# A change to a kernel

A Trainium2 kernel in raw Bass. Each change is traced through the code before it is run; then its result is given, and at the end why.

## The inputs

From the reference program:

~~~python
kernel_name = 'mk_adaln_ffn_d2_seqx_r4_0ea196'
~~~

The reference program's inputs, by name, type and shape:

~~~text
x: float32 [8, 512, 256]
itok_B_0_8: int32 [8]
itok_B_0_7: int32 [8]
L0_cond_W1: float32 [10, 256, 64]
L0_cond_b1: float32 [10, 64]
L0_cond_W2: float32 [10, 64, 256]
L0_cond_b2: float32 [10, 256]
L0_cond_gamma: float32 [10, 256]
L0_cond_beta: float32 [10, 256]
L0_ffn_W1: float32 [1024, 256]
L0_ffn_b1: float32 [1024]
L0_ffn_W2: float32 [256, 1024]
L0_ffn_b2: float32 [256]
L1_cond_weight: float32 [8, 256, 256]
L1_cond_bias: float32 [8, 256]
L1_ffn_w1: float32 [1024, 256]
L1_ffn_conv_w: float32 [1024, 1, 3]
L1_ffn_conv_b: float32 [1024]
L1_ffn_w2: float32 [256, 1024]
~~~

## The kernel

This version passes the check below. Parts that the changes do not touch are left out, as marked.

~~~python
from contextlib import ExitStack
import numpy as np
import concourse.bass as bass
from concourse import mybir
ALU = mybir.AluOpType
ACT = mybir.ActivationFunctionType
AX_X = mybir.AxisListType.X
F32 = mybir.dt.float32
F16 = mybir.dt.float16
BF16 = mybir.dt.bfloat16
I32 = mybir.dt.int32
P = 128
OFFSET = 1536.0
ROUND = float(3 << 22) + 0x6600
QMAX = 127.0
QEPS = 1e-5
LN_EPS = 1e-5
def build_program(nc, t):
    B, S, D = t["x"].shape
    H = t["w1a"].shape[1]
    A = t["cw1"].shape[2]
    L = t["cw1"].shape[0]
    NS = t["cwl1"].shape[0]
    KD = D // P
    KH = H // P
    TB = S // P
    PAIRS = B * TB // 2
    NW = float(H * D)
    assert TB == 4 and KD == 2 and KH == 8 and S == 512 and A == 64 and B % 2 == 0
    with ExitStack() as ctx:
        def sb(name, shape, dt=F32):
            return ctx.enter_context(nc.sbuf_tensor(name, shape, dt))
        def sem(name):
            return ctx.enter_context(nc.semaphore(name))
        def sems(name, n):
            return [sem(f"{name}{k}") for k in range(n)]
        def wait(eng, s, n):
            if isinstance(n, int) and n <= 0:
                return
            eng.wait_ge(s, n)
        psum = ctx.enter_context(nc.psum_tensor("banks", [P, 8, 512], F32))
        def bank(k, n=1):
            return psum[:, k, :] if n == 1 else psum[:, k:k + n, :]
        def bank16(k, dt):
            return psum[:, k, :].bitcast(dt)
        id32 = sb("id32", [P, P])
        id16 = sb("id16", [P, P], F16)
        idb = sb("idb", [P, P], BF16)
        ones = sb("ones", [P, P])
        nhalf = sb("nhalf", [P, 2])
        mask9 = sb("mask9", [9, 3])
        ids_sb = sb("ids_sb", [1, 2 * B], I32)
        raw_all = sb("raw_all", [P, 4, KD * H])
        raw = [raw_all[:, n, :] for n in range(4)]
        tern = [sb(f"tern{n}", [P, KD * H], BF16) for n in range(4)]
        wsum = sb("wsum", [P, 4])
        ws = sb("ws", [P, 4])
        thr = sb("thr", [P, 4])
        nthr = sb("nthr", [P, 4])
        iws = sb("iws", [P, 4])
        bias9b = sb("bias9b", [9, H], BF16)
        b2f = sb("b2f", [P, D])
        taps = sb("taps", [P, KH, 3])
        convb = sb("convb", [P, KH])
        w_up0 = tern[0][:, :].rearrange("p (k h) -> p k h", k=KD)
# ... lines 66 to 84 left out
        sz = sb("sz", [P, 2])
        qsz = [sb(f"qsz{k}", [P, 2]) for k in range(2)]
        dqz = [sb(f"dqz{k}", [P, 2]) for k in range(2)]
# ... lines 88 to 96 left out
        am1 = [sb(f"am1_{k}", [P, 1]) for k in range(2)]
        s1 = [sb(f"s1_{k}", [P, 1]) for k in range(2)]
        qs1 = [sb(f"qs1_{k}", [P, 1]) for k in range(2)]
        dq1 = [[sb(f"dq1_{r}_{k}", [P, 1]) for k in range(2)] for r in range(2)]
        r1 = [sb(f"r1_{k}", [P, H]) for k in range(2)]
        q1T = [sb(f"q1T{k}", [P, KH, P], BF16) for k in range(2)]
        xb = sb("xb", [P, PAIRS, 2, D])
        lowb = r1[0][:, :].bitcast(BF16)
        junk = r1[1][:, :].bitcast(BF16)
        x1 = [sb(f"x1_{k}", [P, 2, D]) for k in range(2)]
        BANK_AD, BANK_DN, BANK_QT, BANK_UP, BANK_T1 = 0, 1, 2, 3, 7
        s_const = sem("s_const")
        s_ident = sem("s_ident")
        s_hone = sem("s_hone")
        s_raw = sems("s_raw", 4)
        s_wsum = sem("s_wsum")
        s_wtot = sem("s_wtot")
        s_wsc = sem("s_wsc")
        s_low = sem("s_low")
        s_tern = sems("s_tern", 4)
        s_b9 = sem("s_b9")
        s_b9ready = sem("s_b9ready")
        s_ids = sem("s_ids")
        s_ldT = sem("s_ldT")
        s_ldx = sem("s_ldx")
# ... lines 122 to 136 left out
        s_dqz = sem("s_dqz")
# ... lines 138 to 144 left out
        s_am1 = sems("s_am1", 2)
        s_s1 = sems("s_s1", 2)
        s_qs1 = sems("s_qs1", 2)
# ... lines 148 to 153 left out
        s_st1 = sems("s_st1", 2)
        s_dq1 = sems("s_dq1", 2)
        scratch = nc.dram_tensor("x_after_layer0", (B, P, TB, D), F32, kind="Internal").ap()
        xb_flat = xb[:, :, :, :].rearrange("p n a d -> p (n a d)")
        x2 = [sb(f"x2_{k}", [P, TB, D]) for k in range(2)]
        wl1 = [sb(f"wl1_{k}", [P, KD, D]) for k in range(2)]
        bl1 = [sb(f"bl1_{k}", [P, D]) for k in range(2)]
# ... lines 161 to 165 left out
        dqy = sb("dqy", [P, TB])
        ry = xb_flat[:, KH * S + TB * D:KH * S + 2 * TB * D].rearrange("p (t d) -> p t d", t=TB)
        yT = [sb(f"yT{k}", [P, KD, S], BF16) for k in range(2)]
        bias9 = [x[0:9].rearrange("p t d -> p (t d)") for x in (x2[0][:, :, :], x2[1][:, :, :])]
        part9 = [x[0:9, :, :].rearrange("p k d -> p (k d)").bitcast(BF16) for x in wl1]
        dqb = [sb(f"dqb{k}", [P, S]) for k in range(2)]
        up2 = xb_flat[:, 0:KH * S].rearrange("p (f s) -> p f s", f=KH)
        conv = [raw_all[:, 2 * k:2 * k + 2, :].rearrange("p a (f s) -> p (a f) s", s=S) for k in range(2)]
# ... lines 174 to 176 left out
        qs2 = [sb(f"qs2_{k}", [P, 1]) for k in range(2)]
        dq2 = [sb(f"dq2_{k}", [P, 1]) for k in range(TB)]
        xr = [sb(f"xr{k}", [P, TB, D]) for k in range(2)]
        bias9 += [x[0:9, :, :].rearrange("p t d -> p (t d)") for x in xr]
        tap2 = [sb(f"tap2_{k}", [P, 2, S]) for k in range(2)]
        o2 = [sb(f"o2_{k}", [P, D]) for k in range(2)]
        BANK_X, BANK_Y, BANK_U, BANK_C, BANK_T2, BANK_D2 = 0, 2, 3, 5, 7, 1
        KT = KH // 2
# ... lines 185 to 218 left out
        def in_slot(i, sp, lag, n):
            k = sp - lag
            if isinstance(i, int) and not 0 <= 2 * i + k < n:
                return None
            return 2 * i + k, k % 2, i + (k - k % 2) // 2
        def item(ap, n):
            return ap[bass.ds(n, 1)].squeeze(0)
        def run(slot, slot2, eng, between=None):
            slot(0, 0)
            if between:
                between()
            for k in range(1, 4):
                slot(k // 2, k % 2)
            with eng.Fori(2, B) as i:
                slot(i, 0)
                slot(i, 1)
            slot(B, 0)
            slot(B, 1)
            slot2(0, 0)
            slot(B + 1, 0)
            for k in range(1, 4):
                slot2(k // 2, k % 2)
            with eng.Fori(2, B // 2) as i:
                slot2(i, 0)
                slot2(i, 1)
            for k in range(B, B + 3):
                slot2(k // 2, k % 2)
# ... lines 246 to 252 left out
        def _(sp):
# ... lines 254 to 276 left out
            def slot(i, sp_):
                if not isinstance(i, int) or 0 <= i < B - 1:
                    if sp_ == 0:
                        load_adapter_in(i + 1)
                    else:
                        load_tokens(i + 1, 2 * i + 2)
                if (c := in_slot(i, sp_, 3, PAIRS)):
                    n, par, h = c
                    sp.wait_ge(s_x1[1], n + 1)
                    sp.dma_start(item(scratch, h)[:, 2 * par:2 * par + 2, :], x1[par][:, :, :]) \
                        .then_inc(s_st1[par], 16)
# ... lines 288 to 303 left out
            def slot2(i, sp_):
                if (a := in_slot(i, sp_, -1, B)):
                    load2(a)
                if (c := in_slot(i, sp_, 3, B)):
                    store2(c, 1)
                    store2(c, 2)
                    store2(c, 3)
                if (c := in_slot(i, sp_, 1, B)):
                    b, par, h = c
                    wait(sp, p_o[TB - 1], b - 1)
                    sp.dma_start(xr[par][:, :, :], item(scratch, b)).then_inc(p_ldr[par], 16)
                if (c := in_slot(i, sp_, 2, B)):
                    store2(c, 0)
# ... lines 317 to 326 left out
            load2((0, 0, 0))
            slot(B, 0)
            slot(B, 1)
            slot2(0, 0)
            slot(B + 1, 0)
            slot2(0, 1)
            slot2(1, 0)
            slot2(1, 1)
# ... lines 335 to 342 left out
        def _(act):
            names = ["w1a", "w2a", "w1b", "w2b"]
            act.dma_start(id32[:, :], t["ident"]).then_inc(s_const, 16)
            act.dma_start(mask9[:, :], t["mask9"]).then_inc(s_const, 16)
            act.dma_start(bias9[0][:, :], t["b1a"].to_broadcast([9, H])).then_inc(s_const, 16)
            act.dma_start(b2f[:, :], t["b2a"].to_broadcast([P, D])).then_inc(s_const, 16)
            act.dma_start(taps[:, :, :], t["taps"].rearrange("(k p) j -> p k j", p=P)).then_inc(s_const, 16)
            act.dma_start(convb[:, :], t["convb"]).then_inc(s_const, 16)
            for n in range(4):
                act.dma_start(raw[n].rearrange("p (k h) -> p k h", k=[KD, KH][n % 2]),
                              t[names[n]].rearrange("(k p) h -> p k h", p=P)).then_inc(s_raw[n], 16)
            for n in range(4):
                act.wait_ge(s_raw[n], 16)
                if n:
                    act.wait_ge(s_wsum, n)
                act.activation(junk, raw[n], ACT.Abs, accum_out=wsum[:, n:n + 1]).then_inc(s_wsum, 1)
            def slot(i, sp):
                a1, a2, b_, c_ = (in_slot(i, sp, lag, PAIRS) for lag in range(4))
                if a1 and sp == 0:
                    n, par, h = a1
                    act.wait_ge(s_hmm, h + 1)
                    act.wait_ge(s_ldT, 48 * (h + 1))
                    wait(act, s_admm, n)
                    act.activation(hT[0:A, :], bank(BANK_AD)[0:A, :], ACT.Relu, bias=cb1[:, 0:1]) \
                        .then_inc(s_relu, 1)
                if b_:
                    gelu(b_, 0)
                if c_:
                    untranspose(c_, 0)
                if a2:
                    n, par, h = a2
                    act.wait_ge(s_qsz, n + 1)
                    wait(act, s_zT, n)
                    for k in range(2):
                        ins = act.activation(rz[:, k, :], z[par][:, k, :], ACT.Copy, scale=qsz[par][:, k:k + 1],
                                             bias=ROUND)
                    ins.then_inc(s_rz, 1)
                if b_:
                    gelu(b_, 1)
                if c_:
                    untranspose(c_, 1)
                if a2:
                    act.wait_ge(s_zT, n + 1)
                    wait(act, s_up[1], n - 1)
                    act.activation(qT[par][:, :, :, :].rearrange("p a k c -> p (a k c)"),
                                   bank16(BANK_QT, F16)[:, 0:512], ACT.Copy, bias=-OFFSET)
                    act.activation(qcT[par][:, :, :].rearrange("p a c -> p (a c)"),
                                   bank16(BANK_QT, BF16)[0:9, 512:768], ACT.Copy).then_inc(s_qT, 1)
# ... lines 391 to 400 left out
                wait(act, s_dn[k], n)
                act.activation(q1T[k][:, :, :].rearrange("p k c -> p (k c)"),
                               bank16(BANK_T1, F16)[:, :], ACT.Copy, bias=-OFFSET).then_inc(s_q1T[k], 1)
            def slot2(i, sp):
                a_, b_, c_, d_ = (in_slot(i, sp, lag, B) for lag in range(4))
                def lead(k):
                    b, par, h = a_
                    act.wait_ge(p_xT[k], b + 1)
                    wait(act, p_lin[k], b)
                    act.activation(x2T[:, 2 * k:2 * k + 2, :, :].rearrange("p a k c -> p (a k c)"),
                                   bank(BANK_X), ACT.Copy).then_inc(p_xTe[k], 1)
# ... lines 412 to 433 left out
                def silu(k):
                    b, par, h = c_
                    act.wait_ge(p_cT[k], b + 1)
                    wait(act, p_r2[(k + 2) % TB], b + 1 if k >= 2 else b)
                    act.activation(g2[k % 2][:, :], bank(BANK_C, 2), ACT.Silu).then_inc(p_silu[k], 1)
                def round2(c, k):
                    b, par, h = c
                    act.wait_ge(p_qs2[k], b + 1)
                    wait(act, p_t2[(k + 2) % TB], b + 1 if k >= 2 else b)
                    act.activation(r2[k % 2][:, :], g2[k % 2][:, :], ACT.Copy, scale=qs2[k % 2][:, 0:1],
                                   bias=ROUND).then_inc(p_r2[k], 1)
# ... lines 445 to 447 left out
                    wait(act, p_dn[(k + 2) % TB], b + 1 if k >= 2 else b)
                    act.activation(q2T[k % 2][:, :, :].rearrange("p k c -> p (k c)"),
                                   bank16(BANK_T2, F16)[:, :], ACT.Copy, bias=-OFFSET).then_inc(p_q2T[k], 1)
                for q in range(4):
                    one, two = c_ if q >= 1 else d_, c_ if q >= 2 else d_
                    if a_ and q == 0:
                        lead(0)
# ... lines 455 to 465 left out
                        silu(q)
                    if one and q != 3:
                        round2(one, (q - 1) % TB)
            run(slot, slot2, act)
        @block.gpsimd
        def _(pool):
            def pwait(s, n):
                if isinstance(n, int) and n <= 0:
                    return
                pool.wait_ge(s, n)
                if not isinstance(n, int):
                    pool.nop(nofuse=True)
            pool.memset(ones[:, :], 1.0).then_inc(s_ident, 1)
            pool.memset(nhalf[:, :], -0.5).then_inc(s_ident, 1)
            pool.wait_ge(s_const, 96)
            pool.tensor_copy(id16[:, :], id32[:, :])
            pool.tensor_copy(idb[:, :], id32[:, :]).then_inc(s_ident, 1)
            pool.wait_ge(s_ident, 3)
            def slot(i, sp):
                a1, a2, b_, c_ = (in_slot(i, sp, lag, PAIRS) for lag in range(4))
                if a2:
                    n, par, h = a2
                    wait(pool, s_zT, n)
                    pwait(s_qsz, n + 1)
                    q = qsz[par]
                    pool.tensor_copy(qshi[:, :], q[:, :]).then_inc(s_split[0], 1)
                    pool.wait_ge(s_split[0], n + 1)
                    pool.tensor_tensor(qsr1[:, :], q[:, :], qshi[:, :], ALU.subtract).then_inc(s_split[1], 1)
                    pool.tensor_copy(qc[:, :, 0, :], qshi[:, :].unsqueeze(2).to_broadcast([P, 2, 3]))
                    pwait(s_split[1], n + 1)
                    pool.tensor_copy(qsmid[:, :], qsr1[:, :]).then_inc(s_split[2], 1)
                    pool.wait_ge(s_split[2], n + 1)
                    pool.tensor_tensor(qsr2[:, :], qsr1[:, :], qsmid[:, :], ALU.subtract).then_inc(s_split[3], 1)
                    pool.tensor_copy(qc[:, :, 1, :], qsmid[:, :].unsqueeze(2).to_broadcast([P, 2, 3]))
                    pwait(s_split[3], n + 1)
                    pool.tensor_copy(qc[:, :, 2, :], qsr2[:, :].unsqueeze(2).to_broadcast([P, 2, 3])) \
                        .then_inc(s_qc, 1)
                if b_:
                    round1(b_, 0)
                if a1:
                    n, par, h = a1
                    pwait(s_mv, n + 1)
                    pool.tensor_scalar(vare[:, :], mv[:, :, 1], LN_EPS, 1.0, ALU.add, ALU.mult).then_inc(s_vare, 1)
                    pool.wait_ge(s_vare, n + 1)
                    pool.tensor_tensor(rstd[:, :], vare[:, :], nhalf[:, :], ALU.pow).then_inc(s_rstd, 1)
                    pwait(s_ldx, 16 * (h + 1))
                    pool.tensor_tensor(xb[:, bass.ds(n, 1), :, :].squeeze(1), xtok[:, 2 * par:2 * par + 2, :],
                                       b2f[:, :].unsqueeze(1).to_broadcast([P, 2, D]), ALU.add).then_inc(s_xb, 1)
                if b_:
                    round1(b_, 1)
# ... lines 516 to 518 left out
                pwait(s_qs1[k], n + 1)
                pool.tensor_scalar(r1[k][:, :], g1[k][:, :], qs1[k][:, 0:1], ROUND, ALU.mult, ALU.add) \
                    .then_inc(s_r1[k], 1)
            def slot2(i, sp):
                a_, b_, c_, d_ = (in_slot(i, sp, lag, B) for lag in range(4))
                def round_y(k):
                    b, par, h = a_
                    wait(pool, p_yT, b)
                    pwait(p_qsy, b + 1)
                    for j in (2 * k, 2 * k + 1):
                        ins = pool.tensor_scalar(ry[:, j, :], y[:, j, :], qsy[:, j:j + 1], ROUND, ALU.mult, ALU.add)
                    ins.then_inc(p_ry[k], 1)
                def middle_tap(q):
                    b, par, h = b_
                    c = conv[par]
                    wait(pool, p_cT[TB - 1], b - 1)
                    pwait(p_a[q], b + 1)
                    for f in (2 * q, 2 * q + 1):
                        ins = pool.tensor_scalar(c[:, f, :], up2[:, f, :], taps[:, f, 1:2],
                                                 convb[:, f:f + 1], ALU.mult, ALU.add)
                    ins.then_inc(p_tap[q], 1)
                    pool.wait_ge(p_tap2[q], b + 1)
                    pool.wait_ge(p_tap[q], b + 1)
                    pool.tensor_tensor(c[:, 2 * q:2 * q + 2, 0:S - 1], c[:, 2 * q:2 * q + 2, 0:S - 1],
                                       tap2[q % 2][:, :, 1:S], ALU.add).then_inc(p_sum[q], 1)
                def round2(k):
                    b, par, h = c_
                    wait(pool, p_t2[(k + 2) % TB], b + 1 if k >= 2 else b)
                    pwait(p_qs2[k], b + 1)
                    pool.tensor_scalar(r2[k % 2][:, :], g2[k % 2][:, :], qs2[k % 2][:, 0:1], ROUND,
                                       ALU.mult, ALU.add).then_inc(p_r2[k], 1)
                for q in range(4):
                    if a_ and q == 2:
                        round_y(0)
                        round_y(1)
                    if b_:
                        middle_tap(q)
                    if c_ and q == 3:
                        round2(q - 1)
            run(slot, slot2, pool)
        @block.vector
        def _(dve):
            dve.memset(hT[A:A + 1, :], 1.0).then_inc(s_hone, 1)
            def ternary(n):
                dve.wait_ge(s_wtot, n + 1)
                dve.tensor_scalar(ws[:, n:n + 1], psum[:, BANK_T1, n:n + 1], 1.0 / NW, QEPS, ALU.mult, ALU.max) \
                    .then_inc(s_wsc, 1)
                dve.wait_ge(s_wsc, 2 * n + 1)
                dve.tensor_scalar(thr[:, n:n + 1], ws[:, n:n + 1], 0.5, None, ALU.mult)
                dve.tensor_scalar(nthr[:, n:n + 1], ws[:, n:n + 1], -0.5, None, ALU.mult)
                dve.reciprocal(iws[:, n:n + 1], ws[:, n:n + 1]).then_inc(s_wsc, 1)
                dve.wait_ge(s_wsc, 2 * n + 2)
                dve.wait_ge(s_raw[n], 16)
                dve.tensor_scalar(lowb, raw[n], nthr[:, n:n + 1], None, ALU.is_lt).then_inc(s_low, 1)
                dve.wait_ge(s_low, n + 1)
                dve.scalar_tensor_tensor(out=tern[n][:, :], in0=raw[n], scalar=thr[:, n:n + 1],
                                         in1=lowb, op0=ALU.is_gt, op1=ALU.subtract).then_inc(s_tern[n], 1)
            def bias_parts():
                n = [0]
                def done(ins):
                    n[0] += 1
                    ins.then_inc(s_b9, 1)
                    dve.wait_ge(s_b9, n[0])
                dve.wait_ge(s_const, 96)
                full, rest, part, rest2 = bias9
                hi, mid = part9
                out9 = bias9b[:, :]
                done(dve.tensor_scalar(part, full, iws[0:9, 0:1], None, ALU.mult))
                done(dve.tensor_copy(hi, part))
                done(dve.tensor_tensor(rest, part, hi, ALU.subtract))
                done(dve.tensor_copy(mid, rest))
                done(dve.tensor_tensor(rest2, rest, mid, ALU.subtract))
                done(dve.tensor_scalar(full, hi, mask9[:, 0:1], None, ALU.mult))
                done(dve.scalar_tensor_tensor(out=part, in0=mid, scalar=mask9[:, 1:2], in1=full,
                                              op0=ALU.mult, op1=ALU.add))
                dve.scalar_tensor_tensor(out=out9, in0=rest2, scalar=mask9[:, 2:3], in1=part,
                                         op0=ALU.mult, op1=ALU.add).then_inc(s_b9ready, 1)
            def quant_scale(am, s, qs, sem_am, sem_s, sem_qs, n):
                dve.wait_ge(sem_am, n)
                dve.tensor_scalar(s, am, QEPS, 1.0 / QMAX, ALU.max, ALU.mult).then_inc(sem_s, 1)
                dve.wait_ge(sem_s, n)
                dve.reciprocal(qs, s).then_inc(sem_qs, 1)
            def slot(i, sp):
                a1, a2, b_, c_ = (in_slot(i, sp, lag, PAIRS) for lag in range(4))
                if b_:
                    absmax1(b_, 0)
                if a1:
                    n, par, h = a1
                    dve.wait_ge(s_admm, n + 1)
                    dve.wait_ge(s_ldx, 16 * (h + 1))
                    dve.tensor_tensor(xx[:, :, :], xtok[:, 2 * par:2 * par + 2, :],
                                      bank(BANK_AD).rearrange("p (a d) -> p a d", a=2), ALU.add).then_inc(s_xx, 1)
                    dve.wait_ge(s_xx, n + 1)
                    dve.bn_stats(stats[:, 0, :], xx[:, 0, :])
                    dve.bn_stats(stats[:, 1, :], xx[:, 1, :]).then_inc(s_stats, 1)
                    dve.wait_ge(s_stats, n + 1)
                    dve.nop(nofuse=True)
                    dve.bn_aggr(mv[:, 0, :], stats[:, 0, :])
                    dve.bn_aggr(mv[:, 1, :], stats[:, 1, :]).then_inc(s_mv, 1)
                if c_:
                    final1(c_, 0)
                if b_:
                    absmax1(b_, 1)
                if a1:
                    dve.wait_ge(s_mv, n + 1)
                    dve.wait_ge(s_ldgb, 32 * (h + 1))
                    for k in range(2):
                        ins = dve.scalar_tensor_tensor(out=zg[:, k, :], in0=xx[:, k, :], scalar=mv[:, k, 0:1],
                                                       in1=gam[:, :], op0=ALU.subtract, op1=ALU.mult)
                    ins.then_inc(s_zg, 1)
                    dve.wait_ge(s_zg, n + 1)
                    dve.wait_ge(s_rstd, n + 1)
                    wait(dve, s_rz, n - 1)
                    for k in range(2):
                        ins = dve.scalar_tensor_tensor(out=z[par][:, k, :], in0=zg[:, k, :],
                                                       scalar=rstd[:, k:k + 1], in1=bet[:, :],
                                                       op0=ALU.mult, op1=ALU.add)
                    ins.then_inc(s_z, 1)
                if c_:
                    final1(c_, 1)
                if a1:
                    dve.wait_ge(s_z, n + 1)
                    dve.tensor_reduce(amz[:, :], z[par][:, :, :], AX_X, ALU.max, apply_absolute_value=True) \
                        .then_inc(s_amz, 1)
                    wait(dve, s_qc, n - 1)
                    wait(dve, s_gelu[1], n - 1)
                    quant_scale(amz[:, :], sz[:, :], qsz[par][:, :], s_amz, s_sz, s_qsz, n + 1)
                    dve.tensor_scalar(dqz[par][:, :], sz[:, :], ws[:, 0:1], None, ALU.mult).then_inc(s_dqz, 1)
            def absmax1(b_, k):
                n, par, h = b_
                dve.wait_ge(s_gelu[k], n + 1)
                dve.tensor_reduce(am1[k][:, :], g1[k][:, :], AX_X, ALU.max, apply_absolute_value=True) \
                    .then_inc(s_am1[k], 1)
                wait(dve, s_r1[k], n)
                quant_scale(am1[k][:, :], s1[k][:, :], qs1[k][:, :], s_am1[k], s_s1[k], s_qs1[k], n + 1)
                dve.tensor_scalar(dq1[par][k][:, :], s1[k][:, :], ws[:, 1:2], None, ALU.mult) \
                    .then_inc(s_dq1[k], 1)
            def final1(c_, k):
                n, par, h = c_
                dve.wait_ge(s_dn[k], n + 1)
                dve.wait_ge(s_xb, n + 1)
                wait(dve, s_st1[par], 16 * h)
                dve.wait_ge(s_dq1[k], n + 1)
                dve.scalar_tensor_tensor(out=x1[par][:, k, :], in0=bank(BANK_DN)[:, k * D:(k + 1) * D],
                                         scalar=dq1[par][k][:, 0:1], in1=xb[:, bass.ds(n, 1), k, :].squeeze(1),
                                         op0=ALU.mult, op1=ALU.add).then_inc(s_x1[k], 1)
            def slot2(i, sp):
                a_, b_, c_, d_ = (in_slot(i, sp, lag, B) for lag in range(4))
                def linear(k):
                    b, par, h = a_
                    dve.wait_ge(p_lin[k], b + 1)
                    dve.wait_ge(p_ldw[par], 32 * (h + 1))
                    wait(dve, p_ry[k], b)
                    dve.tensor_tensor(y[:, 2 * k:2 * k + 2, :], bank(BANK_Y).rearrange("p (a d) -> p a d", a=2),
                                      bl1[par][:, :].unsqueeze(1).to_broadcast([P, 2, D]), ALU.add) \
                        .then_inc(p_y[k], 1)
# ... lines 675 to 682 left out
                def dequant(q):
                    b, par, h = b_
                    dve.wait_ge(p_up[q], b + 1)
                    dve.wait_ge(p_bce, b + 1)
                    dve.tensor_tensor(up2[:, 2 * q:2 * q + 2, :], bank(BANK_U, 2),
                                      dqb[par][:, :].unsqueeze(1).to_broadcast([P, 2, S]), ALU.mult) \
                        .then_inc(p_a[q], 1)
# ... lines 690 to 716 left out
                    dve.scalar_tensor_tensor(out=o2[k % 2][:, :], in0=bank(BANK_D2)[:, (k % 2) * D:(k % 2 + 1) * D],
                                             scalar=dq2[k][:, 0:1], in1=xr[par][:, k, :],
                                             op0=ALU.mult, op1=ALU.add).then_inc(p_o[k], 1)
                for q in range(4):
                    if b_:
                        dequant(q)
                    one, three = c_ if q >= 1 else d_, c_ if q >= 3 else d_
# ... lines 724 to 732 left out
                    if a_ and q == 1:
                        linear(1)
                        scale_y()
            def other_weights():
                ternary(2)
                ternary(3)
            ternary(0)
            bias_parts()
            ternary(1)
            run(slot, slot2, dve, other_weights)
        @block.tensor
        def _(pe):
            pe.wait_ge(s_ident, 3)
            def weight_total(n):
                pe.wait_ge(s_wsum, n + 1)
                wait(pe, s_wsc, 2 * n - 1)
                pe.matmul(psum[:, BANK_T1, n:n + 1], ones[:, :], wsum[:, n:n + 1], start=True, stop=True) \
                    .then_inc(s_wtot, 1)
# ... lines 751 to 810 left out
            def slot(i, sp):
                a1, a2, b_, c_ = (in_slot(i, sp, lag, PAIRS) for lag in range(4))
                if a1 and sp == 0:
                    adapter_in(a1)
                if b_:
                    if isinstance(i, int) and (i, sp) == (1, 0):
                        pe.wait_ge(s_tern[0], 1)
                        pe.wait_ge(s_b9ready, 1)
                    up1(b_, 0)
                if c_:
                    if isinstance(i, int) and (i, sp) == (1, 1):
                        pe.wait_ge(s_tern[1], 1)
                        pe.wait_ge(s_wsc, 7)
                    transpose1(c_, 0)
                if a1:
                    adapter_out(a1)
                if b_:
                    up1(b_, 1)
                if c_:
                    down1(c_, 0)
                    transpose1(c_, 1)
                if a2:
                    transpose_z(a2)
                if c_:
                    down1(c_, 1)
            def other_totals():
                weight_total(2)
                weight_total(3)
            def slot2(i, sp):
                a_, b_, c_, d_ = (in_slot(i, sp, lag, B) for lag in range(4))
                def transpose_x(k):
                    b, par, h = a_
# ... lines 843 to 853 left out
                def linear(k):
                    b, par, h = a_
                    pe.wait_ge(p_xTe[k], b + 1)
                    pe.wait_ge(p_ldw[par], 32 * (h + 1))
                    if k == 0:
                        wait(pe, p_yTe, b)
                    else:
                        pe.wait_ge(p_y[0], b + 1)
                    for a in range(2):
                        for j in range(KD):
                            ins = pe.matmul(bank(BANK_Y)[:, a * D:(a + 1) * D], x2T[:, 2 * k + a, j, :],
                                            wl1[par][:, j, :], start=(j == 0), stop=(j == KD - 1))
                    ins.then_inc(p_lin[k], 1)
# ... lines 867 to 929 left out
                        ins = pe.matmul(bank(BANK_D2)[:, (k % 2) * D:(k % 2 + 1) * D], q2T[k % 2][:, f, :],
                                        w_dn1[:, f, :], start=(f == 0), stop=(f == KH - 1))
                    ins.then_inc(p_dn[k], 1)
                if isinstance(i, int) and (i, sp) == (0, 0):
                    pe.wait_ge(s_xx, PAIRS)
                    pe.wait_ge(s_qT, PAIRS)
                    pe.wait_ge(s_tern[3], 1)
                if isinstance(i, int) and (i, sp) == (0, 1):
                    pe.wait_ge(s_x1[1], PAIRS)
                for q in range(4):
                    two = c_ if q >= 2 else d_
                    coming = b_ if q < 3 else a_
                    if a_ and q == 0:
# ... lines 943 to 958 left out
                    if coming and q:
                        if isinstance(i, int) and (i, sp, q) == (0, 0, 3):
                            pe.wait_ge(s_gelu[1], PAIRS)
                        up(coming, (q + 1) % TB)
                    if two:
                        down2(two, (q - 2) % TB)
            weight_total(0)
            weight_total(1)
            pe.wait_ge(s_hone, 1)
            run(slot, slot2, pe, other_totals)
def kernel(x, itok_B_0_8, itok_B_0_7, L0_cond_W1, L0_cond_b1, L0_cond_W2, L0_cond_b2, L0_cond_gamma,
           L0_cond_beta, L0_ffn_W1, L0_ffn_b1, L0_ffn_W2, L0_ffn_b2, L1_cond_weight, L1_cond_bias,
           L1_ffn_w1, L1_ffn_conv_w, L1_ffn_conv_b, L1_ffn_w2):
    import concourse.bacc as bacc
    from concourse.bass_utils import run_bass_kernel_spmd
    def lay(a):
        return np.ascontiguousarray(a)
    x = np.asarray(x)
    B, S, D = x.shape
    arrays = {
# ... lines 979 to 986 left out
        "gamma": lay(L0_cond_gamma),
        "beta": lay(L0_cond_beta),
        "w1a": lay(np.asarray(L0_ffn_W1).T),
        "b1a": lay(np.asarray(L0_ffn_b1)[None, :]),
        "w2a": lay(np.asarray(L0_ffn_W2).T),
        "b2a": lay(np.asarray(L0_ffn_b2)[None, :]),
        "cwl1": lay(np.asarray(L1_cond_weight).transpose(0, 2, 1)),
# ... lines 994 to 996 left out
        "convb": lay(np.asarray(L1_ffn_conv_b).reshape(-1, P).T),
        "w2b": lay(np.asarray(L1_ffn_w2).T),
        "ident": np.eye(P, dtype=np.float32),
        "mask9": lay(np.tile(np.eye(3, dtype=np.float32), (3, 1))),
    }
    nc = bacc.Bacc("TRN2", target_bir_lowering=False, num_devices=1)
    t = {}
    for name, a in arrays.items():
        t[name] = nc.dram_tensor(f"in_{name}", a.shape, mybir.dt.from_np(a.dtype), kind="ExternalInput").ap()
    t["out"] = nc.dram_tensor("out_y", (B, S, D), F32, kind="ExternalOutput").ap()
# ... lines 1007 to 1010 left out
~~~

## The check

Each version is built for the chip and then run in the instruction-level simulator with its race detector on. The run must end, and the outputs must be finite and agree with the reference within bounds. A version can fail by a data race, a semaphore race, a deadlock, NaN or inf, wrong values, a read of memory that it has not written, or a refusal by the build. The simulator fills memory that was never written with NaN and refuses most reads of bytes that still belong to an earlier tile. The race detector takes semaphore waits and drains, with what follows from them, as order. Queue order serves between TensorE's matmuls and transposes, except in the row-tile case below; on another engine it does not order a compute instruction's write after an earlier compute instruction's read, whatever the distance. It also counts as data races, when nothing orders them, two engines on one PSUM bank and 32-partition quadrant, reads included; two matmuls from different row tiles of one tiling mode into one bank and quadrant; and two Pool instructions in which different Q7 cores both read or both write the same 16 partitions, the cores being counted from each operand's start partition. A wait on an engine's compute instruction covers its earlier compute instructions. Most reads of SBUF or PSUM bytes last written under another tensor's name are refused, padding included.

## Change 1, to the kernel above

~~~diff
--- before.py
+++ after.py
@@ -48,7 +48,6 @@
         idb = sb("idb", [P, P], BF16)
         ones = sb("ones", [P, P])
         nhalf = sb("nhalf", [P, 2])
-        mask9 = sb("mask9", [9, 3])
         ids_sb = sb("ids_sb", [1, 2 * B], I32)
         raw_all = sb("raw_all", [P, 4, KD * H])
         raw = [raw_all[:, n, :] for n in range(4)]
@@ -59,6 +58,9 @@
         nthr = sb("nthr", [P, 4])
         iws = sb("iws", [P, 4])
         bias9b = sb("bias9b", [9, H], BF16)
+        b1c = sb("b1c", [P, KH])
+        b1rest = [sb(f"b1rest{k}", [P, KH]) for k in range(3)]
+        b1parts = sb("b1parts", [P, 3, KH], BF16)
         b2f = sb("b2f", [P, D])
         taps = sb("taps", [P, KH, 3])
         convb = sb("convb", [P, KH])
@@ -101,7 +103,7 @@
         r1 = [sb(f"r1_{k}", [P, H]) for k in range(2)]
         q1T = [sb(f"q1T{k}", [P, KH, P], BF16) for k in range(2)]
         xb = sb("xb", [P, PAIRS, 2, D])
-        lowb = r1[0][:, :].bitcast(BF16)
+        lowb = xb[:, 0:2, :, :].rearrange("p n a d -> p (n a d)").bitcast(BF16)
         junk = r1[1][:, :].bitcast(BF16)
         x1 = [sb(f"x1_{k}", [P, 2, D]) for k in range(2)]
         BANK_AD, BANK_DN, BANK_QT, BANK_UP, BANK_T1 = 0, 1, 2, 3, 7
@@ -114,8 +116,9 @@
         s_wsc = sem("s_wsc")
         s_low = sem("s_low")
         s_tern = sems("s_tern", 4)
+        s_b1 = sem("s_b1")
+        s_b1dram = sem("s_b1dram")
         s_b9 = sem("s_b9")
-        s_b9ready = sem("s_b9ready")
         s_ids = sem("s_ids")
         s_ldT = sem("s_ldT")
         s_ldx = sem("s_ldx")
@@ -154,6 +157,7 @@
         s_st1 = sems("s_st1", 2)
         s_dq1 = sems("s_dq1", 2)
         scratch = nc.dram_tensor("x_after_layer0", (B, P, TB, D), F32, kind="Internal").ap()
+        b1_scratch = nc.dram_tensor("b1_parts", (3, P, KH), BF16, kind="Internal").ap()
         xb_flat = xb[:, :, :, :].rearrange("p n a d -> p (n a d)")
         x2 = [sb(f"x2_{k}", [P, TB, D]) for k in range(2)]
         wl1 = [sb(f"wl1_{k}", [P, KD, D]) for k in range(2)]
@@ -166,8 +170,6 @@
         dqy = sb("dqy", [P, TB])
         ry = xb_flat[:, KH * S + TB * D:KH * S + 2 * TB * D].rearrange("p (t d) -> p t d", t=TB)
         yT = [sb(f"yT{k}", [P, KD, S], BF16) for k in range(2)]
-        bias9 = [x[0:9].rearrange("p t d -> p (t d)") for x in (x2[0][:, :, :], x2[1][:, :, :])]
-        part9 = [x[0:9, :, :].rearrange("p k d -> p (k d)").bitcast(BF16) for x in wl1]
         dqb = [sb(f"dqb{k}", [P, S]) for k in range(2)]
         up2 = xb_flat[:, 0:KH * S].rearrange("p (f s) -> p f s", f=KH)
         conv = [raw_all[:, 2 * k:2 * k + 2, :].rearrange("p a (f s) -> p (a f) s", s=S) for k in range(2)]
@@ -177,7 +179,6 @@
         qs2 = [sb(f"qs2_{k}", [P, 1]) for k in range(2)]
         dq2 = [sb(f"dq2_{k}", [P, 1]) for k in range(TB)]
         xr = [sb(f"xr{k}", [P, TB, D]) for k in range(2)]
-        bias9 += [x[0:9, :, :].rearrange("p t d -> p (t d)") for x in xr]
         tap2 = [sb(f"tap2_{k}", [P, 2, S]) for k in range(2)]
         o2 = [sb(f"o2_{k}", [P, D]) for k in range(2)]
         BANK_X, BANK_Y, BANK_U, BANK_C, BANK_T2, BANK_D2 = 0, 2, 3, 5, 7, 1
@@ -223,19 +224,20 @@
             return 2 * i + k, k % 2, i + (k - k % 2) // 2
         def item(ap, n):
             return ap[bass.ds(n, 1)].squeeze(0)
-        def run(slot, slot2, eng, between=None):
-            slot(0, 0)
-            if between:
-                between()
-            for k in range(1, 4):
+        def run(slot, slot2, eng, after=()):
+            for k in range(4):
                 slot(k // 2, k % 2)
+                if k in after:
+                    after[k]()
             with eng.Fori(2, B) as i:
                 slot(i, 0)
                 slot(i, 1)
-            slot(B, 0)
-            slot(B, 1)
-            slot2(0, 0)
-            slot(B + 1, 0)
+            for k in range(3):
+                slot(B + k // 2, k % 2)
+                if 2 * B + k in after:
+                    after[2 * B + k]()
+                slot2(0, 0, (k,))
+            slot2(0, 0, (3,))
             for k in range(1, 4):
                 slot2(k // 2, k % 2)
             with eng.Fori(2, B // 2) as i:
@@ -327,8 +329,8 @@
             load2((0, 0, 0))
             slot(B, 0)
             slot(B, 1)
+            slot(B + 1, 0)
             slot2(0, 0)
-            slot(B + 1, 0)
             slot2(0, 1)
             slot2(1, 0)
             slot2(1, 1)
@@ -343,19 +345,26 @@
         def _(act):
             names = ["w1a", "w2a", "w1b", "w2b"]
             act.dma_start(id32[:, :], t["ident"]).then_inc(s_const, 16)
-            act.dma_start(mask9[:, :], t["mask9"]).then_inc(s_const, 16)
-            act.dma_start(bias9[0][:, :], t["b1a"].to_broadcast([9, H])).then_inc(s_const, 16)
+            act.dma_start(b1c[:, :], t["b1a"]).then_inc(s_const, 16)
             act.dma_start(b2f[:, :], t["b2a"].to_broadcast([P, D])).then_inc(s_const, 16)
             act.dma_start(taps[:, :, :], t["taps"].rearrange("(k p) j -> p k j", p=P)).then_inc(s_const, 16)
             act.dma_start(convb[:, :], t["convb"]).then_inc(s_const, 16)
             for n in range(4):
                 act.dma_start(raw[n].rearrange("p (k h) -> p k h", k=[KD, KH][n % 2]),
                               t[names[n]].rearrange("(k p) h -> p k h", p=P)).then_inc(s_raw[n], 16)
-            for n in range(4):
-                act.wait_ge(s_raw[n], 16)
-                if n:
-                    act.wait_ge(s_wsum, n)
-                act.activation(junk, raw[n], ACT.Abs, accum_out=wsum[:, n:n + 1]).then_inc(s_wsum, 1)
+            def sums(first):
+                for n in (first, first + 1):
+                    act.wait_ge(s_raw[n], 16)
+                    if n:
+                        act.wait_ge(s_wsum, n)
+                    act.activation(junk, raw[n], ACT.Abs, accum_out=wsum[:, n:n + 1]).then_inc(s_wsum, 1)
+            def bias_rows():
+                act.wait_ge(s_b1, 6)
+                act.dma_start(b1_scratch.rearrange("j p k -> p j k"), b1parts[:, :, :]).then_inc(s_b1dram, 16)
+                act.wait_ge(s_b1dram, 16)
+                for i in range(3):
+                    act.dma_start(bias9b[3 * i:3 * i + 3, :], b1_scratch.rearrange("j p k -> j (p k)")) \
+                        .then_inc(s_b9, 16)
             def slot(i, sp):
                 a1, a2, b_, c_ = (in_slot(i, sp, lag, PAIRS) for lag in range(4))
                 if a1 and sp == 0:
@@ -401,7 +410,7 @@
                 wait(act, s_dn[k], n)
                 act.activation(q1T[k][:, :, :].rearrange("p k c -> p (k c)"),
                                bank16(BANK_T1, F16)[:, :], ACT.Copy, bias=-OFFSET).then_inc(s_q1T[k], 1)
-            def slot2(i, sp):
+            def slot2(i, sp, quarters=(0, 1, 2, 3)):
                 a_, b_, c_, d_ = (in_slot(i, sp, lag, B) for lag in range(4))
                 def lead(k):
                     b, par, h = a_
@@ -448,7 +457,7 @@
                     wait(act, p_dn[(k + 2) % TB], b + 1 if k >= 2 else b)
                     act.activation(q2T[k % 2][:, :, :].rearrange("p k c -> p (k c)"),
                                    bank16(BANK_T2, F16)[:, :], ACT.Copy, bias=-OFFSET).then_inc(p_q2T[k], 1)
-                for q in range(4):
+                for q in quarters:
                     one, two = c_ if q >= 1 else d_, c_ if q >= 2 else d_
                     if a_ and q == 0:
                         lead(0)
@@ -466,7 +475,11 @@
                         silu(q)
                     if one and q != 3:
                         round2(one, (q - 1) % TB)
-            run(slot, slot2, act)
+            def first_sums():
+                sums(0)
+                sums(2)
+                bias_rows()
+            run(slot, slot2, act, {0: first_sums})
         @block.gpsimd
         def _(pool):
             def pwait(s, n):
@@ -477,7 +490,7 @@
                     pool.nop(nofuse=True)
             pool.memset(ones[:, :], 1.0).then_inc(s_ident, 1)
             pool.memset(nhalf[:, :], -0.5).then_inc(s_ident, 1)
-            pool.wait_ge(s_const, 96)
+            pool.wait_ge(s_const, 80)
             pool.tensor_copy(id16[:, :], id32[:, :])
             pool.tensor_copy(idb[:, :], id32[:, :]).then_inc(s_ident, 1)
             pool.wait_ge(s_ident, 3)
@@ -519,7 +532,7 @@
                 pwait(s_qs1[k], n + 1)
                 pool.tensor_scalar(r1[k][:, :], g1[k][:, :], qs1[k][:, 0:1], ROUND, ALU.mult, ALU.add) \
                     .then_inc(s_r1[k], 1)
-            def slot2(i, sp):
+            def slot2(i, sp, quarters=(0, 1, 2, 3)):
                 a_, b_, c_, d_ = (in_slot(i, sp, lag, B) for lag in range(4))
                 def round_y(k):
                     b, par, h = a_
@@ -547,7 +560,7 @@
                     pwait(p_qs2[k], b + 1)
                     pool.tensor_scalar(r2[k % 2][:, :], g2[k % 2][:, :], qs2[k % 2][:, 0:1], ROUND,
                                        ALU.mult, ALU.add).then_inc(p_r2[k], 1)
-                for q in range(4):
+                for q in quarters:
                     if a_ and q == 2:
                         round_y(0)
                         round_y(1)
@@ -559,7 +572,7 @@
         @block.vector
         def _(dve):
             dve.memset(hT[A:A + 1, :], 1.0).then_inc(s_hone, 1)
-            def ternary(n):
+            def weight_scale(n):
                 dve.wait_ge(s_wtot, n + 1)
                 dve.tensor_scalar(ws[:, n:n + 1], psum[:, BANK_T1, n:n + 1], 1.0 / NW, QEPS, ALU.mult, ALU.max) \
                     .then_inc(s_wsc, 1)
@@ -567,6 +580,7 @@
                 dve.tensor_scalar(thr[:, n:n + 1], ws[:, n:n + 1], 0.5, None, ALU.mult)
                 dve.tensor_scalar(nthr[:, n:n + 1], ws[:, n:n + 1], -0.5, None, ALU.mult)
                 dve.reciprocal(iws[:, n:n + 1], ws[:, n:n + 1]).then_inc(s_wsc, 1)
+            def ternary(n):
                 dve.wait_ge(s_wsc, 2 * n + 2)
                 dve.wait_ge(s_raw[n], 16)
                 dve.tensor_scalar(lowb, raw[n], nthr[:, n:n + 1], None, ALU.is_lt).then_inc(s_low, 1)
@@ -577,22 +591,18 @@
                 n = [0]
                 def done(ins):
                     n[0] += 1
-                    ins.then_inc(s_b9, 1)
-                    dve.wait_ge(s_b9, n[0])
-                dve.wait_ge(s_const, 96)
-                full, rest, part, rest2 = bias9
-                hi, mid = part9
-                out9 = bias9b[:, :]
-                done(dve.tensor_scalar(part, full, iws[0:9, 0:1], None, ALU.mult))
-                done(dve.tensor_copy(hi, part))
-                done(dve.tensor_tensor(rest, part, hi, ALU.subtract))
+                    ins.then_inc(s_b1, 1)
+                    dve.wait_ge(s_b1, n[0])
+                dve.wait_ge(s_wsc, 2)
+                dve.wait_ge(s_const, 80)
+                full, rest, rest2 = (x[:, :] for x in b1rest)
+                hi, mid, low = (b1parts[:, j, :] for j in range(3))
+                done(dve.tensor_scalar(full, b1c[:, :], iws[:, 0:1], None, ALU.mult))
+                done(dve.tensor_copy(hi, full))
+                done(dve.tensor_tensor(rest, full, hi, ALU.subtract))
                 done(dve.tensor_copy(mid, rest))
                 done(dve.tensor_tensor(rest2, rest, mid, ALU.subtract))
-                done(dve.tensor_scalar(full, hi, mask9[:, 0:1], None, ALU.mult))
-                done(dve.scalar_tensor_tensor(out=part, in0=mid, scalar=mask9[:, 1:2], in1=full,
-                                              op0=ALU.mult, op1=ALU.add))
-                dve.scalar_tensor_tensor(out=out9, in0=rest2, scalar=mask9[:, 2:3], in1=part,
-                                         op0=ALU.mult, op1=ALU.add).then_inc(s_b9ready, 1)
+                dve.tensor_copy(low, rest2).then_inc(s_b1, 1)
             def quant_scale(am, s, qs, sem_am, sem_s, sem_qs, n):
                 dve.wait_ge(sem_am, n)
                 dve.tensor_scalar(s, am, QEPS, 1.0 / QMAX, ALU.max, ALU.mult).then_inc(sem_s, 1)
@@ -608,9 +618,15 @@
                     dve.wait_ge(s_ldx, 16 * (h + 1))
                     dve.tensor_tensor(xx[:, :, :], xtok[:, 2 * par:2 * par + 2, :],
                                       bank(BANK_AD).rearrange("p (a d) -> p a d", a=2), ALU.add).then_inc(s_xx, 1)
+                if b_:
+                    scale1(b_, 0)
+                if a1:
                     dve.wait_ge(s_xx, n + 1)
                     dve.bn_stats(stats[:, 0, :], xx[:, 0, :])
                     dve.bn_stats(stats[:, 1, :], xx[:, 1, :]).then_inc(s_stats, 1)
+                if b_:
+                    inverse1(b_, 0)
+                if a1:
                     dve.wait_ge(s_stats, n + 1)
                     dve.nop(nofuse=True)
                     dve.bn_aggr(mv[:, 0, :], stats[:, 0, :])
@@ -626,6 +642,9 @@
                         ins = dve.scalar_tensor_tensor(out=zg[:, k, :], in0=xx[:, k, :], scalar=mv[:, k, 0:1],
                                                        in1=gam[:, :], op0=ALU.subtract, op1=ALU.mult)
                     ins.then_inc(s_zg, 1)
+                if b_:
+                    scale1(b_, 1)
+                if a1:
                     dve.wait_ge(s_zg, n + 1)
                     dve.wait_ge(s_rstd, n + 1)
                     wait(dve, s_rz, n - 1)
@@ -634,12 +653,15 @@
                                                        scalar=rstd[:, k:k + 1], in1=bet[:, :],
                                                        op0=ALU.mult, op1=ALU.add)
                     ins.then_inc(s_z, 1)
-                if c_:
-                    final1(c_, 1)
+                if b_:
+                    inverse1(b_, 1)
                 if a1:
                     dve.wait_ge(s_z, n + 1)
                     dve.tensor_reduce(amz[:, :], z[par][:, :, :], AX_X, ALU.max, apply_absolute_value=True) \
                         .then_inc(s_amz, 1)
+                if c_:
+                    final1(c_, 1)
+                if a1:
                     wait(dve, s_qc, n - 1)
                     wait(dve, s_gelu[1], n - 1)
                     quant_scale(amz[:, :], sz[:, :], qsz[par][:, :], s_amz, s_sz, s_qsz, n + 1)
@@ -649,8 +671,16 @@
                 dve.wait_ge(s_gelu[k], n + 1)
                 dve.tensor_reduce(am1[k][:, :], g1[k][:, :], AX_X, ALU.max, apply_absolute_value=True) \
                     .then_inc(s_am1[k], 1)
+            def scale1(b_, k):
+                n, par, h = b_
+                dve.wait_ge(s_am1[k], n + 1)
+                dve.tensor_scalar(s1[k][:, :], am1[k][:, :], QEPS, 1.0 / QMAX, ALU.max, ALU.mult) \
+                    .then_inc(s_s1[k], 1)
+            def inverse1(b_, k):
+                n, par, h = b_
                 wait(dve, s_r1[k], n)
-                quant_scale(am1[k][:, :], s1[k][:, :], qs1[k][:, :], s_am1[k], s_s1[k], s_qs1[k], n + 1)
+                dve.wait_ge(s_s1[k], n + 1)
+                dve.reciprocal(qs1[k][:, :], s1[k][:, :]).then_inc(s_qs1[k], 1)
                 dve.tensor_scalar(dq1[par][k][:, :], s1[k][:, :], ws[:, 1:2], None, ALU.mult) \
                     .then_inc(s_dq1[k], 1)
             def final1(c_, k):
@@ -662,7 +692,7 @@
                 dve.scalar_tensor_tensor(out=x1[par][:, k, :], in0=bank(BANK_DN)[:, k * D:(k + 1) * D],
                                          scalar=dq1[par][k][:, 0:1], in1=xb[:, bass.ds(n, 1), k, :].squeeze(1),
                                          op0=ALU.mult, op1=ALU.add).then_inc(s_x1[k], 1)
-            def slot2(i, sp):
+            def slot2(i, sp, quarters=(0, 1, 2, 3)):
                 a_, b_, c_, d_ = (in_slot(i, sp, lag, B) for lag in range(4))
                 def linear(k):
                     b, par, h = a_
@@ -717,7 +747,7 @@
                     dve.scalar_tensor_tensor(out=o2[k % 2][:, :], in0=bank(BANK_D2)[:, (k % 2) * D:(k % 2 + 1) * D],
                                              scalar=dq2[k][:, 0:1], in1=xr[par][:, k, :],
                                              op0=ALU.mult, op1=ALU.add).then_inc(p_o[k], 1)
-                for q in range(4):
+                for q in quarters:
                     if b_:
                         dequant(q)
                     one, three = c_ if q >= 1 else d_, c_ if q >= 3 else d_
@@ -733,13 +763,17 @@
                     if a_ and q == 1:
                         linear(1)
                         scale_y()
-            def other_weights():
-                ternary(2)
-                ternary(3)
-            ternary(0)
-            bias_parts()
-            ternary(1)
-            run(slot, slot2, dve, other_weights)
+            def first_layer_weights():
+                weight_scale(0)
+                bias_parts()
+                ternary(0)
+                weight_scale(1)
+                ternary(1)
+            def other_scales():
+                weight_scale(2)
+                weight_scale(3)
+            run(slot, slot2, dve, {0: first_layer_weights, 1: other_scales,
+                                   2 * B: lambda: ternary(2), 2 * B + 1: lambda: ternary(3)})
         @block.tensor
         def _(pe):
             pe.wait_ge(s_ident, 3)
@@ -815,7 +849,7 @@
                 if b_:
                     if isinstance(i, int) and (i, sp) == (1, 0):
                         pe.wait_ge(s_tern[0], 1)
-                        pe.wait_ge(s_b9ready, 1)
+                        pe.wait_ge(s_b9, 48)
                     up1(b_, 0)
                 if c_:
                     if isinstance(i, int) and (i, sp) == (1, 1):
@@ -833,10 +867,10 @@
                     transpose_z(a2)
                 if c_:
                     down1(c_, 1)
-            def other_totals():
-                weight_total(2)
-                weight_total(3)
-            def slot2(i, sp):
+            def totals(first):
+                weight_total(first)
+                weight_total(first + 1)
+            def slot2(i, sp, quarters=(0, 1, 2, 3)):
                 a_, b_, c_, d_ = (in_slot(i, sp, lag, B) for lag in range(4))
                 def transpose_x(k):
                     b, par, h = a_
@@ -936,7 +970,7 @@
                     pe.wait_ge(s_tern[3], 1)
                 if isinstance(i, int) and (i, sp) == (0, 1):
                     pe.wait_ge(s_x1[1], PAIRS)
-                for q in range(4):
+                for q in quarters:
                     two = c_ if q >= 2 else d_
                     coming = b_ if q < 3 else a_
                     if a_ and q == 0:
@@ -962,10 +996,8 @@
                         up(coming, (q + 1) % TB)
                     if two:
                         down2(two, (q - 2) % TB)
-            weight_total(0)
-            weight_total(1)
             pe.wait_ge(s_hone, 1)
-            run(slot, slot2, pe, other_totals)
+            run(slot, slot2, pe, {0: lambda: totals(0), 1: lambda: totals(2)})
 def kernel(x, itok_B_0_8, itok_B_0_7, L0_cond_W1, L0_cond_b1, L0_cond_W2, L0_cond_b2, L0_cond_gamma,
            L0_cond_beta, L0_ffn_W1, L0_ffn_b1, L0_ffn_W2, L0_ffn_b2, L1_cond_weight, L1_cond_bias,
            L1_ffn_w1, L1_ffn_conv_w, L1_ffn_conv_b, L1_ffn_w2):
@@ -987,7 +1019,7 @@
         "gamma": lay(L0_cond_gamma),
         "beta": lay(L0_cond_beta),
         "w1a": lay(np.asarray(L0_ffn_W1).T),
-        "b1a": lay(np.asarray(L0_ffn_b1)[None, :]),
+        "b1a": lay(np.asarray(L0_ffn_b1).reshape(P, -1)),
         "w2a": lay(np.asarray(L0_ffn_W2).T),
         "b2a": lay(np.asarray(L0_ffn_b2)[None, :]),
         "cwl1": lay(np.asarray(L1_cond_weight).transpose(0, 2, 1)),
@@ -997,7 +1029,6 @@
         "convb": lay(np.asarray(L1_ffn_conv_b).reshape(-1, P).T),
         "w2b": lay(np.asarray(L1_ffn_w2).T),
         "ident": np.eye(P, dtype=np.float32),
-        "mask9": lay(np.tile(np.eye(3, dtype=np.float32), (3, 1))),
     }
     nc = bacc.Bacc("TRN2", target_bir_lowering=False, num_devices=1)
     t = {}
~~~

### Trace

1. The diff, hunk by hunk.
 - `mask9` goes; `b1c`, `b1rest`, `b1parts` come.
 - `lowb` moves from `r1[0]` to `xb[:, 0:2, :, :]`.
 - `s_b9ready` goes; `s_b1`, `s_b1dram` come; `s_b9` now counts DMAs. `b1_scratch` is new in DRAM, and the aliases `bias9`, `part9` go.
 - `run` takes a map `after`, and mixes `slot(B..)` with quarters of `slot2(0, 0)`. SP swaps `slot(B + 1, 0)` and `slot2(0, 0)`.
 - ACT: `s_const` gets five loads; the sums and the new `bias_rows` run after slot (0,0).
 - Pool waits for 80; `slot2` takes `quarters` on four engines.
 - DVE: `ternary` is split into `weight_scale` and `ternary`; `bias_parts` is rewritten; `absmax1` is split into `absmax1`, `scale1` and `inverse1`; the weight work runs inside `run`.
 - PE: `s_b9` 48; totals run after slots 0 and 1.
 - Host: `b1a` is reshaped to [P, 8].

2. Constants. ACT issues `id32`, `b1c`, `b2f`, `taps`, `convb`: five times 16 is 80, and both `pool.wait_ge(s_const, 80)` and `dve.wait_ge(s_const, 80)` ask for the full sum. That count agrees.

3. Bias rows. `reshape(P, -1)` puts h = 8p + k at partition p, column k. `b1_scratch` is (3, P, KH), so reading it as `"j p k -> j (p k)"` gives row j the part j in order of h. Rows 3i to 3i+2 of `bias9b` take parts 0, 1, 2. The removed mask, an `eye(3)` tiled three times, chose part r % 3 for row r, which is the same arrangement.
 `done` increments `s_b1` five times and the last copy makes six, matching `act.wait_ge(s_b1, 6)`. The reload follows `act.wait_ge(s_b1dram, 16)`, which is the completion wait that the Trainium skill (DMA: Bandwidth & Descriptors) asks for when a DMA reads what another wrote. Three loads of 16 give the 48 that PE waits for. `iws[:, 0:1]` is written on all 128 partitions and waited for by `s_wsc` 2.

4. Start-up semaphores. Can PE, ACT and DVE block one another after slot (0,0)? ACT runs `sums(0)` and `sums(2)`, needing only `s_raw` and its own `s_wsum`, then waits for `s_b1`. PE's `weight_total(0)` needs `s_wsum` 1, and `weight_total(1)` needs `s_wsum` 2 and `s_wsc` 1, the first increment of `weight_scale(0)`. DVE's `weight_scale(0)` needs `s_wtot` 1. PE's `weight_total(2)` needs `s_wsc` 3, reached in `weight_scale(1)`, before DVE's slot (0,1). `weight_total(3)` needs 5, from `weight_scale(2)`. The chain advances. PE's later `wait_ge(s_wsc, 7)` is met by the first increment of `weight_scale(3)`.

5. The new place of `lowb`. Size: KD*H is 2048 BF16, 4096 bytes; `xb[:, 0:2]` is 2 x 2 x 256 F32, also 4096 bytes. The shape fits, and it covers pairs 0 and 1 completely.
 Who else writes those bytes? Pool, in `slot`: `pool.tensor_tensor(xb[:, bass.ds(n, 1), :, :].squeeze(1), xtok..., b2f...).then_inc(s_xb, 1)`, under `if a1`. `in_slot(0, 0, 0, PAIRS)` gives n = 0, so Pool writes `xb[:, 0]` in its slot (0,0). Its waits are `s_mv` 1, its own `s_vare`, and `s_ldx` 16.

6. Is DVE's `ternary(0)` ordered with that write? DVE's program is slot (0,0), then `weight_scale(0)`, `bias_parts()`, `ternary(0)`.
 - In slot (0,0) DVE's wait on Pool is `dve.wait_ge(s_rstd, 1)`. Pool increments `s_rstd` on the instruction before the `xb` write, so this wait does not cover it.
 - `wait(dve, s_qc, n - 1)` has -1 and is dropped; `final1`, which waits for `s_xb`, does not run before pair 0 reaches lag 3, in slot (1,1).
 - In the weight work, up to the `lowb` write, the waits are `s_wtot`, `s_wsc`, `s_const`, `s_b1`, `s_raw[0]`. `s_wtot` comes from PE, which waits for ACT's `s_wsum`; ACT waits for a raw load. `adapter_in`, `adapter_out` and the SP loads are left out, but the printed part of the chain names neither `s_xb` nor a later Pool increment.
 So `dve.tensor_scalar(lowb, raw[n], ...)` and Pool's write to `xb[:, 0]` are two writes by different engines to the same bytes. In the other direction, Pool's write waits for `s_mv`, which precedes `ternary(0)`, and not for `s_low` or `s_tern`. Neither order is enforced.

7. What about pair 1? Pool's write to `xb[:, 1]` needs `s_mv` 2, from DVE's slot (0,1), which follows `ternary(1)`; `s_mv` 2 therefore covers the readers and writers of `lowb` in `ternary(0)` and `ternary(1)`, and `ternary(2)` and `ternary(3)` come after `final1` has waited for `s_xb`. Pair 1 closes and pair 0 does not. In practice Pool's write probably lands first, since DVE still waits for the weight sums; `lowb` then destroys the residual of pair 0 that `final1` adds, so values would be wrong too.

8. The split scales. `scale1` waits for `s_am1`, `inverse1` for `s_r1` and `s_s1`. `s1[k]` is rewritten only after the same engine's earlier readers; `s_qs1` and `s_dq1` follow them, and `final1(c_, 0)` waits for `s_dq1`, whose wait on DVE covers the earlier reciprocal. For k = 1, `final1(c_, 1)` now follows `inverse1(b_, 1)`, and its own wait on `s_dq1[1]` n+1 is already met; `dq1` is doubled by `par`. `scale1(n+1)` meets `s1[1]` read by the multiply for n, covered by that `s_dq1` wait in a slot between. These orders stand.

9. The tail of `run`. PE's new order is slot (B,0), `slot2(0, 0, (0,))`, slot (B,1). The unchanged test `(i, sp) == (0, 0)` makes PE wait for `s_tern[3]` 1 before quarter 0. DVE runs `ternary(3)` under key 2B+1, after slot (B,1). In that slot, `in_slot(B, 1, 2, 2B)` gives n = 2B-1 and `absmax1` waits for `s_gelu[0]` 2B; `in_slot(B, 1, 3, 2B)` gives 2B-2 and `final1` waits for `s_dn[0]` 2B-1. PE calls `up1` for 2B-1 and `down1` for 2B-2 in its own slot (B,1), behind the blocked wait. The bodies are left out, but those calls are the printed producers. PE then waits for DVE and DVE for PE: a hang at the end of layer 0.

10. Weighing. Two faults stand. The unordered pair of writes to `xb[:, 0]` comes at the first pair, as soon as both writes have executed, whichever lands first, since no wait orders them. The cycle on `s_tern[3]` would stop the run only after all the loop trips of layer 0. The wrong residual would show only in a finished output. The race detector is met first, so the forecast is a data race between Pool's `xb` write and DVE's `lowb` write, with the hang as the next candidate.

Verdict before the run: it fails with a data race (chance of passing: 2 in 100).

### Result

The version read memory that it had not written, or went out of bounds.

~~~text
RuntimeError: Attempt to read data for sbuf tensor ws (id: 18) accessed memory that's uninitialized
~~~

## Trying a fix

The message names a read of unwritten `ws`. The last line of DVE's pair work, the `dqz[par]` multiply, reads `ws[:, 0:1]` already in slot (0,0). The change runs `first_layer_weights`, whose `weight_scale(0)` writes that column, only after this slot; before, `ternary(0)` preceded `run`. The repair must delay pair 0's multiply until after `weight_scale(0)`. Moving the scale ahead of slot (0,0) would undo the intended overlap. The other early `ws` reader, `inverse1`, starts in slot (1,0), after `weight_scale(1)`. The same moves misplace two more items, found in steps 6 and 9: `lowb` overwrites pair 0's `xb`, and PE waits for `s_tern[3]` too early. Pairs 2 and 3 of `xb`, and PE's quarter 3, suit them.

~~~diff
--- before.py
+++ after.py
@@ -104,5 +104,5 @@
         q1T = [sb(f"q1T{k}", [P, KH, P], BF16) for k in range(2)]
         xb = sb("xb", [P, PAIRS, 2, D])
-        lowb = xb[:, 0:2, :, :].rearrange("p n a d -> p (n a d)").bitcast(BF16)
+        lowb = xb[:, 2:4, :, :].rearrange("p n a d -> p (n a d)").bitcast(BF16)
         junk = r1[1][:, :].bitcast(BF16)
         x1 = [sb(f"x1_{k}", [P, 2, D]) for k in range(2)]
@@ -666,5 +666,8 @@
                     wait(dve, s_gelu[1], n - 1)
                     quant_scale(amz[:, :], sz[:, :], qsz[par][:, :], s_amz, s_sz, s_qsz, n + 1)
-                    dve.tensor_scalar(dqz[par][:, :], sz[:, :], ws[:, 0:1], None, ALU.mult).then_inc(s_dqz, 1)
+                    if not isinstance(i, int) or (i, sp) != (0, 0):
+                        dequant_z(par)
+            def dequant_z(par):
+                dve.tensor_scalar(dqz[par][:, :], sz[:, :], ws[:, 0:1], None, ALU.mult).then_inc(s_dqz, 1)
             def absmax1(b_, k):
                 n, par, h = b_
@@ -766,4 +769,5 @@
             def first_layer_weights():
                 weight_scale(0)
+                dequant_z(0)
                 bias_parts()
                 ternary(0)
@@ -968,5 +972,4 @@
                     pe.wait_ge(s_xx, PAIRS)
                     pe.wait_ge(s_qT, PAIRS)
-                    pe.wait_ge(s_tern[3], 1)
                 if isinstance(i, int) and (i, sp) == (0, 1):
                     pe.wait_ge(s_x1[1], PAIRS)
@@ -994,4 +997,5 @@
                         if isinstance(i, int) and (i, sp, q) == (0, 0, 3):
                             pe.wait_ge(s_gelu[1], PAIRS)
+                            pe.wait_ge(s_tern[3], 1)
                         up(coming, (q + 1) % TB)
                     if two:
~~~

Pair 0's multiply now follows the `s_wsc` 1 wait, and `s_dqz` keeps its count and order. Pool writes pair 2 of `xb` only after `s_mv` 3, behind `ternary(1)`; both late ternaries come after `final1` has used pairs 2 and 3. PE reaches its `s_tern[3]` wait after slot (B + 1,0), so DVE can finish `ternary(3)`. The risk is left-out code in the mixed tail: bank reuse, or `ry` over the last pairs of `xb` if B is small. A pass is likelier than not. Chance of passing: 70 in 100.

The patched version passed the check.

The pass confirms the three mends together; no hunk was tested alone, and the patched version was not run on a chip. It cures the fault: pair 0's multiply reads a written scale, and no check is loosened. Every part of the change stays, except that `lowb` now lies on pairs 2 and 3 of `xb`, pair 0's multiply leaves its slot and comes ahead of `bias_parts()`, and PE's wait for `s_tern[3]` moves to quarter 3.

## Why change 1 failed

The deciding rule is the check's refusal of memory not yet written, and the order comes from the code. Both instructions stand on one queue, so the read comes too early on every schedule. Before the change, `ternary(0)` wrote the scale ahead of `run(...)`, which protected the multiply. A chip would be harmed: pair 0's `dqz` would be scaled by whatever SBUF held.

The trace in hindsight. Step 6 walked DVE's slot (0,0) for waits on Pool and never for operands. That a moved producer still preceded its readers was assumed; searching `ws[` in the printed DVE code would have shown the read. Step 10 then ranked the `xb` race "met first", although this read stands earlier on the same queue than `ternary(0)`.

Step 8 also gives a wrong closing line. `scale1(n+1, k)` precedes `final1(c_, k)` in its slot, so that slot's `s_dq1` wait for pair n comes too late. What orders it is `dve.wait_ge(s_am1[k], n + 1)` in `scale1`: the awaited reduce follows pair n's multiply on DVE, and a wait covers earlier instructions.

The hang in step 9 and the race in steps 6 and 7 rest on the printed lines, with bodies such as `up1`, `down1` and `adapter_in` left out. The patched version mends both, but no run showed either of them.

To carry over. When set-up work is moved behind the first trip of a loop body, list every buffer that work writes and search that first trip for reads of them, on the same engine as well as on others.
